# A change to a kernel

A Trainium2 kernel in raw Bass. Each change is traced through the code before it is run; then its result is given, and at the end why.

## The inputs

From the reference program:

~~~python
kernel_name = 'mk_gps_d1_gnn_r8_e2eb9b'
~~~

The reference program's inputs, by name, type and shape:

~~~text
x: float32 [6250, 256]
src: int32 [106250]
dst: int32 [106250]
edge_attr_64: float32 [106250, 64]
L0_gnn_u: float32 [64, 128]
L0_gnn_W1: float32 [448, 512]
L0_gnn_b1: float32 [512]
L0_gnn_W2: float32 [512, 256]
L0_gnn_b2: float32 [256]
L0_mix_Wq: float32 [4, 256, 256]
L0_mix_Wk: float32 [4, 256, 256]
L0_mix_Wv: float32 [4, 256, 256]
L0_mix_Wo: float32 [4, 256, 256]
L0_mix_bo: float32 [4, 256]
L0_mix_ln1_g: float32 [4, 256]
L0_mix_ln1_b: float32 [4, 256]
L0_mix_W1: float32 [4, 256, 1024]
L0_mix_b1: float32 [4, 1024]
L0_mix_W2: float32 [4, 1024, 256]
L0_mix_b2: float32 [4, 256]
L0_mix_ln2_g: float32 [4, 256]
L0_mix_ln2_b: float32 [4, 256]
L0_ffn_router_w: float32 [32, 256]
L0_ffn_router_b: float32 [32]
L0_ffn_W1: float32 [32, 256, 64]
L0_ffn_b1: float32 [32, 64]
L0_ffn_W2: float32 [32, 64, 256]
L0_ffn_b2: float32 [32, 256]
~~~

## The kernel

This version passes the check below. Parts that the changes do not touch are left out, as marked.

~~~python
from contextlib import ExitStack
import concourse.bass as bass
from concourse import mybir
F32 = mybir.dt.float32
F32R = mybir.dt.float32r
I32 = mybir.dt.int32
U32 = mybir.dt.uint32
ALU = mybir.AluOpType
ACT = mybir.ActivationFunctionType
AX = mybir.AxisListType.X
P = 125
TILES = 50
# ... lines 13 to 15 left out
GROUPS = TILES // PAIR
LAST = GROUPS - 1
GT = PAIR * P
N = P * TILES
LAYERS = 4
# ... lines 21 to 26 left out
ECOL = EDGES // P
ROW = EA + 1
SEG = 1024
SEGR = SEG // 128
ETILES = -(-EDGES // SEG)
ESEGS = ETILES + TILES - 1
# ... lines 33 to 48 left out
ROWS_LN = LAYERS * KC
NROW = 4 * ROWS_LN + LAYERS * FC + GHC + 1
# ... lines 51 to 53 left out
SPARE = ETILES * SEG - EDGES
SPARE_P = SPARE // 2
BROW = 33
XPIECE = 25
BLOCK_FIRST = (0, 4, 8, 12, 16, 20, 24)
BLOCK_LAST = (3, 7, 11, 15, 19, 23, 24)
BLOCKS = len(BLOCK_FIRST)
BLOCK_OF = [sum(g >= f for f in BLOCK_FIRST) - 1 for g in range(GROUPS)]
# ... lines 62 to 71 stand in the diff
def build(nc, x, src, edge_attr, u, gW1, gb1, gW2, gb2, Wq, Wk, Wv, Wo, bo, ln1_g, ln1_b, mW1, mb1, mW2, mb2,
          ln2_g, ln2_b, rw, rb, fW1, fb1, fW2, fb2, out):
    edges_sorted = nc.dram_tensor("edges_sorted", (ETILES * SEG, ROW), F32, kind="Internal").ap()
    tokens_sorted = nc.dram_tensor("tokens_sorted", (N, YROW), F32, kind="Internal").ap()
    queries = [nc.dram_tensor(f"queries{i}", (N, D), F32, kind="Internal").ap() for i in range(2)]
# ... lines 77 to 80 left out
    with ctx:
# ... lines 82 to 85 left out
        bank = [ctx.enter_context(nc.psum_tensor(f"bank{i}", [128, 512], F32)) for i in range(8)]
        PT, PQ, PQT, PM, PH0, PH1, PY, PS = bank
# ... lines 88 to 96 left out
        iota_seg = sb("iota_seg", [128, ESEGS])
        iota_part = sb("iota_part", [128, 1])
        ekind = sb("ekind", [128, ESEGS])
        ekind_i = sb("ekind_i", [1, ESEGS], I32)
        efirst_i = sb("efirst_i", [1, ESEGS], I32)
        segtmp = sb("segtmp", [1, ESEGS])
# ... lines 103 to 108 left out
        cmp = sb("cmp", [TILES, ESEGS])
# ... lines 110 to 142 left out
        xh2 = [sb(f"xh2_{i}", [P, PAIR, D], F32, layers) for i in range(XR)]
# ... lines 144 to 171 left out
        tile_of = stage[:, 1, :, :].rearrange("p c r -> p (c r)")[:, 0:ECOL]
        sorting = ExitStack()
        kmask = [sb(f"kmask{i}", [P, ECOL], F32, sorting) for i in range(2)]
# ... lines 175 to 245 left out
        def sems(names):
            return [ctx.enter_context(nc.semaphore(n)) for n in names.split()]
        src_loaded, rows_loaded, w_mix, w_1, w_2, w_b2 = sems("src_loaded rows_loaded w_mix w_1 w_2 w_b2")
        X_LOADED = [ctx.enter_context(nc.semaphore(f"x_loaded{i}")) for i in range(TILES // XPIECE)]
        gw_raw, gw_hi, gw_lo, rw_raw, f_w, attr0, attr1 = sems("gw_raw gw_hi gw_lo rw_raw f_w attr0 attr1")
# ... lines 251 to 257 stand in the diff
        w1_hi, w1_lo, w2_hi, w2_lo, b1_pe, b1_ready, b2_rows = sems("w1_hi w1_lo w2_hi w2_lo b1_pe b1_ready b2_rows")
        q_in, q_out, q_T, q_copied, a_prod, a_res = sems("q_in q_out q_T q_copied a_prod a_res")
        a_ve, a_root, a_xh, a_xT, a_hi, a_lo = sems("a_ve a_root a_xh a_xT a_hi a_lo")
        f_up, f_gelu, f_hi, f_lo, f_dn, f_res = sems("f_up f_gelu f_hi f_lo f_dn f_res")
        f_ve, f_root = sems("f_ve f_root")
        k_xh, k_xT, k_h, k_prod, k_copied = sems("k_xh k_xT k_h k_prod k_copied")
        s_prod, s_sub, s_exp, s_done = sems("s_prod s_sub s_exp s_done")
        x_norm, = sems("x_norm")
        m_pair, m_T, m_diag, m_fall, m_bc, m_copied, m_scale = sems("m_pair m_T m_diag m_fall m_bc m_copied m_scale")
        g_sub, g_exp, g_sum, g_prod, g_sumT, g_acc = sems("g_sub g_exp g_sum g_prod g_sumT g_acc")
        c_scaled, c_T, c_aff, c_vg, c_mask, c_out, c_ready = sems("c_scaled c_T c_aff c_vg c_mask c_out c_ready")
        S_IN = [ctx.enter_context(nc.semaphore(f"s_in{i}")) for i in range(RIN)]
        s_kb, s_oh, s_hi = sems("s_kb s_oh s_hi")
        s_lo, s_pe, s_add, s_ones = sems("s_lo s_pe s_add s_ones")
        gcol_pe, gcol_ready, n_in0, n_in1, n_xn, n_an, n_T = sems("gcol_pe gcol_ready n_in0 n_in1 n_xn n_an n_T")
        n_hi, n_lo, n_H, n_relu, n_hhi, n_hlo, n_Y, n_x, n_y = sems("n_hi n_lo n_H n_relu n_hhi n_hlo n_Y n_x n_y")
        n_z, n_zT, n_zTs, n_log, n_top, rw_T, rw_ready = sems("n_z n_zT n_zTs n_log n_top rw_T rw_ready")
        F_IN = [ctx.enter_context(nc.semaphore(f"f_in{i}")) for i in range(YIN)]
        f_bias, f_ones, f_scat, f_z, f_bT, f_bTs = sems("f_bias f_ones f_scat f_z f_bT f_bTs")
        f_T, f_zT, f_h, f_hs, f_hT, f_hTs, f_o = sems("f_T f_zT f_h f_hs f_hT f_hTs f_o")
        f_row, f_idx, f_out0, f_out1, f_out2 = sems("f_row f_idx f_out0 f_out1 f_out2")
# ... lines 279 to 295 left out
        def pipeline(depth, body):
            for i in range(GROUPS + depth):
                body(i, lambda d, i=i: 0 <= i - d < GROUPS)
        def segments(eng, depth, body):
            def step(q, r, live):
                body(live, lambda d: (YIN * q + (r - d), (r - d) % YIN, q if r >= d else q - 1,
                                      (r - d) % OUTS, YIN // OUTS * q + (r - d) // OUTS))
            for r in range(YIN):
                step(0, r, lambda d, r=r: d <= r)
            with eng.Fori(1, FSEGS // YIN) as q:
                for r in range(YIN):
                    step(q, r, lambda d: True)
            for r in range(depth):
                step(FSEGS // YIN, r, lambda d, r=r: d > r)
        ALL = LAYERS * GROUPS
        ALL_BLOCKS = LAYERS * BLOCKS
        def nth(l, g):
            return l * GROUPS + g
        def block(l, b):
            return l * BLOCKS + b
        def first_of_block(g):
            return g in BLOCK_FIRST
        def queries_free(l, g):
            return l * GROUPS if l == LAYERS else min(l * GROUPS + max(g, 0), l * GROUPS + GROUPS)
        def gcol(which, l, k):
            r = which * ROWS_LN + l * KC + k
# ... lines 322 to 329 stand in the diff
                    step(l, t)
                if l < LAYERS - 1:
                    drain(l)
        def scatter_plan():
            plan, done = {}, 0
            for l in range(LAYERS):
                for t in range(-1, GROUPS):
                    if l > 0 and t >= 0:
                        plan[l, t] = SCATTERS_STEP[l]
                plan[l, GROUPS] = (SCATTERS_DRAIN, 0) if l < LAYERS - 1 else (EDGES, 0)
# ... lines 340 to 359 left out
        def load_segment(eng, n, slot):
            first = eng.value_load(efirst_i[0:1, bass.ds(n, 1)], min_val=0, max_val=(ETILES - 1) * SEG)
# ... lines 362 to 364 left out
            eng.dma_start(rows_in[slot][:, :, :],
                          edges_sorted[bass.ds(first, SEG), :].rearrange("(p r) c -> p r c", r=SEGR)).then_inc(S_IN[slot], 16)
        block_ = ctx.enter_context(nc.Block())
        def sum_exponentials(eng, ops, l, g):
            m, b = nth(l, g), BLOCK_OF[g]
            eng.wait_ge(g_exp, m + 1)
            if first_of_block(g):
                if block(l, b):
                    eng.wait_ge(g_sumT, block(l, b))
# ... lines 374 to 378 left out
        def _(sp):
# ... lines 380 to 384 left out
            for a, n in ((ln1_g, ROWS_LN), (ln1_b, ROWS_LN), (ln2_g, ROWS_LN), (ln2_b, ROWS_LN), (mb1, LAYERS * FC)):
# ... lines 386 to 391 left out
            def load_mixer(l):
                sp.wait_ge(s_prod, l * GROUPS)
                sp.wait_ge(k_prod, l * GROUPS)
# ... lines 395 to 427 left out
            def attr_after(l, t):
                for lo, hi in SCATTER.get((l, t), ()):
# ... lines 430 to 432 left out
            def step(l, t):
                if 0 <= l and t + 2 < GROUPS:
                    load_queries(l, t + 2)
                if l < LAYERS - 1 and t >= 2:
                    store_queries(l + 1, t - 2)
                attr_after(l, t)
                if l >= 0 and t == -1:
                    if l < LAYERS - 1:
                        load_mixer(l + 1)
                    if l < LAYERS - 1:
                        load_up(l + 1)
            def drain(l):
                store_queries(l + 1, LAST - 1)
# ... lines 446 to 449 left out
                store_queries(l + 1, LAST)
                attr_after(l, GROUPS)
# ... lines 452 to 454 left out
            passes(step, drain)
            attr_after(LAYERS - 1, GROUPS)
# ... lines 457 to 472 left out
            with sp.Fori(1, ESEGS // RIN) as q:
                for slot in range(0, RIN, 2):
                    load_segment(sp, RIN * q + slot, slot)
            load_segment(sp, ESEGS - 1, 0)
            sp.wait_ge(s_lo, ESEGS)
            sp.wait_ge(s_kb, ESEGS)
# ... lines 479 to 483 left out
            sp.wait_ge(s_pe, ESEGS)
            sp.dma_start(fw2[0:EH, :].rearrange("p (e h) -> p e h", h=D), fW2.rearrange("e p h -> p e h")).then_inc(f_w, 16)
            sp.dma_start(fw2[EH:EH + 1, :], fb2.rearrange("(a e) h -> a (e h)", a=1)).then_inc(f_w, 16)
            with sp.Fori(1, GROUPS // 2) as q:
# ... lines 488 to 491 left out
            sp.wait_ge(n_x, 2 * (GROUPS - 2) - 1)
            sp.wait_ge(n_xn, GROUPS - 2)
            load_x(GROUPS - 1, 0)
            sp.wait_ge(n_top, 6 * GROUPS)
# ... lines 496 to 512 left out
        def _(pool):
# ... lines 514 to 523 left out
            nc.gpsimd.affine_select(out=ident[:, :], in_=ones[:, :], compare_op=ALU.is_equal, fill=0.0,
# ... lines 525 to 531 left out
            for tile, pattern, mult in ((iota_node, [[TILES, P]], 0), (iota_seg, [[1, ESEGS]], 0), (iota_part, [[1, 1]], 1)):
                nc.gpsimd.iota(tile[:, :], pattern=pattern, base=0, channel_multiplier=mult,
                               allow_small_or_imprecise_dtypes=True).then_inc(consts, 1)
            own = [0]
            def own_step(instruction):
                instruction.then_inc(p_step, 1)
                own[0] += 1
            own_step(nc.gpsimd.memset(stage[:, 0, :, EA:ROW], -1.0))
            pool.wait_ge(p_step, own[0])
            pool.dma_start(edges_sorted[EDGES:ETILES * SEG, :].rearrange("(p r) c -> p r c", r=SPARE // SPARE_P),
                           stage[0:SPARE_P, 0, 0:SPARE // SPARE_P, :]).then_inc(spare_written, 16)
            pool.wait_ge(spare_written, 16)
            nc.gpsimd.memset(pos_f, 0.0).then_inc(e_acc, 1)
            def root(ve, counted_ve, n, o, done):
                pool.wait_ge(counted_ve, n + 1)
                nc.gpsimd.tensor_tensor(o[:, :], ve[:, :], minus_half[:, :], ALU.pow).then_inc(done, 1)
            def attention_root(l, g):
                root(ve1, a_ve, nth(l, g), r1, a_root)
            def forward_root(l, g):
                root(ve2, f_ve, nth(l, g), r2, f_root)
# ... lines 552 to 557 stand in the diff
                pool.wait_ge(e_acc, b + 1)
                pool.wait_ge(p_step, own[0])
                nc.gpsimd.tensor_tensor(pos_f, pos_f, krank[slot][:, :], ALU.add).then_inc(e_acc, 1)
            def scatter(span):
                for i in range(*span):
                    c, j = i // CH, i % CH
                    slot = c % 2
                    if j == 0:
# ... lines 566 to 568 left out
                        pool.wait_ge(p_step, own[0])
                        pool.wait_ge(ATTR[slot], 16 * (c // 2 + 1))
                    nc.gpsimd.indirect_dma_start(
                        out=edges_sorted, out_offset=bass.IndirectOffsetOnAxis(ap=pos_i[:, i:i + 1], axis=0),
                        in_=stage[:, slot, j, :], in_offset=None).then_inc(SCATTERED[slot], 16)
            def step(l, t):
                before, after = SCATTER.get((l, t), ((0, 0), (0, 0)))
# ... lines 576 to 581 stand in the diff
                    attention_root(l, t + 1)
                if l < LAYERS - 1:
                    for g in WEIGH_AT.get(t, ()):
                        key_sum(l + 1, g)
                if l == 0 and t >= 0:
                    place(2 * t + 1, 1)
                scatter(after)
            def drain(l):
                if l >= 0:
                    forward_root(l, LAST)
                for g in range(BLOCK_FIRST[-2], GROUPS):
                    key_sum(l + 1, g)
                for span in SCATTER.get((l, GROUPS), ()):
                    scatter(span)
            passes(step, drain)
            for span in SCATTER[LAYERS - 1, GROUPS]:
# ... lines 598 to 601 left out
            def seg_low(n, slot, turn):
                loaded, used = counted(pool, 16 * turn + 16), counted(pool, n - 3)
                tile = ekind[:, bass.ds(n, 1)].to_broadcast((128, SEGR))
# ... lines 605 to 616 left out
            with pool.Fori(1, ESEGS // RIN) as q:
                for slot in range(RIN):
                    seg_low(RIN * q + slot, slot, q)
            seg_low(ESEGS - 1, 0, ESEGS // RIN)
# ... lines 621 to 642 left out
        def _(act):
# ... lines 644 to 649 left out
            def normalise_input(g):
                act.wait_ge(ln_stats, 1)
                act.wait_ge(k_xh, g + 1)
                for t in (PAIR * g, PAIR * g + 1):
                    a = ident_act(res_row(t), res_row(t), scale=xst[:, t, 0:1], bias=xst[:, t, 1:2])
                a.then_inc(x_norm, 1)
# ... lines 656 to 670 left out
            def copy_queries(l, g):
                n = nth(l, g)
                act.wait_ge(q_T, n + 1)
                if n:
                    act.wait_ge(a_prod, n)
                nc.scalar.copy(qT[:, :, :], chunks(PQT)).then_inc(q_copied, 1)
# ... lines 677 to 682 left out
            def key_affine(l, g):
                m = nth(l, g)
                act.wait_ge(k_xT, m + 1)
                if m:
                    act.wait_ge(s_prod, m)
                    act.wait_ge(k_prod, m)
                for k in range(KC):
                    a = ident_act(h2[:, k, :], chunks(PT)[:, k, :], scale=gcol(LN1_G, l, k), bias=gcol(LN1_B, l, k))
                a.then_inc(k_h, 1)
            def copy_keys(l, g):
                m = nth(l, g)
                act.wait_ge(k_prod, m + 1)
                if m >= KR:
                    act.wait_ge(g_sub, m - KR + 1)
                nc.scalar.copy(kr[m % KR][:, :, :], paired(PK)).then_inc(k_copied, 1)
            def exp_queries(l, g):
                act.wait_ge(s_sub, nth(l, g) + 1)
                nc.scalar.activation(qd[:, :, :], qd[:, :, :], ACT.Exp, scale=SCALE).then_inc(s_exp, 1)
            def exp_keys(l, g):
                m = nth(l, g)
                act.wait_ge(g_sub, m + 1)
                nc.scalar.activation(ek[m % 2][:, :, :], ek[m % 2][:, :, :], ACT.Exp, scale=SCALE).then_inc(g_exp, 1)
            def copy_max(l, b):
                act.wait_ge(m_bc, block(l, b) + 1)
                act.wait_ge(g_sub, nth(l, BLOCK_FIRST[b]))
                nc.scalar.copy(mbc[:, :], PK[0:P, D:2 * D]).then_inc(m_copied, 1)
            def exp_scale(l, b):
                if b > 0:
                    act.wait_ge(m_fall, (BLOCKS - 1) * l + b)
                    nc.scalar.activation(fexp_k[:, b % 2, :], fd[:, :], ACT.Exp, scale=SCALE).then_inc(m_scale, 1)
            def up_high(l):
                act.wait_ge(w_1, 16 * (l + 1))
                if l:
                    act.wait_ge(f_up, 4 * GROUPS * l)
                for k in range(KC):
                    a = ident_act(w1[0][:, k, :], raw[:, k * FF:(k + 1) * FF], scale=gcol(LN2_G, l, k))
                a.then_inc(w1_hi, 1)
            def down_high(l):
                act.wait_ge(w_2, 16 * (l + 1))
                if l:
                    act.wait_ge(f_dn, 4 * GROUPS * l)
# ... lines 724 to 761 stand in the diff
                copy_max(l + 1, BLOCKS - 2)
                exp_queries(l + 1, LAST - 1)
# ... lines 764 to 772 stand in the diff
                copy_max(l + 1, BLOCKS - 1)
                exp_scale(l + 1, BLOCKS - 1)
                exp_keys(l + 1, LAST)
                exp_queries(l + 1, LAST)
            passes(step, drain)
# ... lines 778 to 789 left out
            with act.Fori(1, ESEGS // RIN - 1) as q:
# ... lines 791 to 793 left out
            for n in range(ESEGS - 1 - RIN, ESEGS):
                seg_hi(n, n % RIN, n // RIN)
                if n + AHEAD < ESEGS - 1:
# ... lines 797 to 869 left out
            act.wait_ge(n_top, 6 * GROUPS)
# ... lines 871 to 875 left out
        def _(dve):
# ... lines 877 to 880 left out
            def step_(instruction):
                instruction.then_inc(v_step, 1)
                steps[0] += 1
            def stepped():
                dve.wait_ge(v_step, steps[0])
            def variance(st, w):
                two_mean, half_diff, m2, diff2, var_sum, var = (w[:, r, :] for r in range(6))
                stepped()
# ... lines 889 to 891 left out
                stepped()
                step_(nc.vector.tensor_tensor(diff2, half_diff, half_diff, ALU.mult))
                stepped()
                step_(nc.vector.scalar_tensor_tensor(out=var_sum, in0=diff2, scalar=D / 4.0, in1=m2, op0=ALU.mult, op1=ALU.add))
                stepped()
                step_(nc.vector.tensor_scalar(var, var_sum, 1.0 / D, EPS, ALU.mult, ALU.add))
            def newton(v, o, w, wi):
                stepped()
# ... lines 900 to 916 left out
            def kind_tables(nk, width, segs, kind, kind_int, first_int, turn, o):
# ... lines 918 to 936 left out
                nc.vector.tensor_scalar(cmp[0:nk, 0:segs], iota_seg[0:nk, 0:segs], kcol[0:nk, 1:2], None, ALU.is_ge).then_inc(sort_dve, 1)
# ... lines 938 to 941 left out
                nc.vector.tensor_tensor(segtmp[:, 0:segs], iota_seg[0:1, 0:segs], kind[0:1, 0:segs], ALU.subtract).then_inc(sort_dve, 1)
# ... lines 943 to 945 left out
            def count_edges(b):
                dve.wait_ge(r_cnt, b)
                nc.vector.tensor_scalar(scr[0][:, :], tile_of, iota_seg[0:P, b:b + 1], 0.0, ALU.is_equal, ALU.add,
                                        accum_out=cnt[:, b:b + 1]).then_inc(r_cnt, 1)
# ... lines 950 to 997 left out
            def attention_residual(l, g):
                n = nth(l, g)
                if l == 0:
                    dve.wait_ge(x_norm, g + 1)
                dve.wait_ge(a_prod, n + 1)
                nc.vector.tensor_tensor(pair(res, g), pair(res, g), paired(PMQ), ALU.add).then_inc(a_res, 1)
                statistics(g, a_res, bn1, mv1, ve1, n, a_ve)
            def attention_normalise(l, g):
                n = nth(l, g)
                dve.wait_ge(a_root, n + 1)
                if n:
                    dve.wait_ge(a_xT, n)
                normalise(xh1, g, mv1, r1).then_inc(a_xh, 1)
# ... lines 1011 to 1013 left out
            def hidden_low(l, g, c):
                dve.wait_ge(f_hi, 4 * nth(l, g) + c + 1)
                nc.vector.tensor_tensor(hidh[c % 2][1][:, :, :], hid[c % 2][:, :, :], f32(hidh[c % 2][0][:, :, :]),
                                        ALU.subtract).then_inc(f_lo, 1)
            def forward_residual(l, g):
                n = nth(l, g)
                dve.wait_ge(f_dn, 4 * n + 4)
                nc.vector.tensor_tensor(pair(res, g), pair(res, g), paired(PY), ALU.add).then_inc(f_res, 1)
                if l < LAYERS - 1:
                    statistics(g, f_res, bn2, mv2, ve2, n, f_ve)
            def key_normalise(l, g):
                m = nth(l, g)
                if m >= XR:
                    dve.wait_ge(g_prod, m - XR + 1)
                    dve.wait_ge(k_xT, m - XR + 1)
# ... lines 1029 to 1038 left out
            def key_max(l, g):
                m = nth(l, g)
                dve.wait_ge(k_copied, m + 1)
                if first_of_block(g):
                    step_(nc.vector.tensor_copy(kmax[:, :, :], kr[m % KR][:, :, :]))
                else:
                    dve.wait_ge(v_step, max_seen[0])
                    step_(nc.vector.tensor_tensor(kmax[:, :, :], kmax[:, :, :], kr[m % KR][:, :, :], ALU.max))
                max_seen[0] = steps[0]
            def block_max(l, b):
                n = block(l, b)
# ... lines 1050 to 1055 left out
                if b == 0:
                    step_(nc.vector.tensor_reduce(now, chunks(PK, KC, P), AX, ALU.max))
                    stepped()
                else:
                    before = mrun[:, 1 - b % 2, :]
                    step_(nc.vector.tensor_reduce(mnew[:, :], chunks(PK, KC, P), AX, ALU.max))
                    stepped()
                    step_(nc.vector.tensor_tensor(now, mnew[:, :], before, ALU.max))
                    stepped()
# ... lines 1065 to 1073 left out
            def subtract_max(l, g):
                m, b = nth(l, g), BLOCK_OF[g]
                dve.wait_ge(m_copied, block(l, b) + 1)
                if m >= 2:
                    dve.wait_ge(g_prod, m - 1)
                    dve.wait_ge(g_sum, m - 1)
                nc.vector.tensor_tensor(ek[m % 2][:, :, :], kr[m % KR][:, :, :], mbc[:, :].unsqueeze(1).to_broadcast((P, PAIR, D)),
                                        ALU.subtract).then_inc(g_sub, 1)
# ... lines 1082 to 1084 left out
            def add_block(l, b):
                n = block(l, b)
                dve.wait_ge(g_prod, nth(l, BLOCK_LAST[b]) + 1)
# ... lines 1088 to 1104 left out
            def softmax_queries(l, g):
                m = nth(l, g)
                dve.wait_ge(s_prod, m + 1)
                q3 = PMQ[0:P, :].rearrange("p (h d) -> p h d", d=DH)
                step_(nc.vector.tensor_reduce(qstat[:, 0, :], q3, AX, ALU.max))
                stepped()
                if m:
                    dve.wait_ge(s_done, m)
                nc.vector.tensor_tensor(qd[:, :, :].rearrange(heads, d=DH), q3,
                                        qstat[:, 0, :].unsqueeze(2).to_broadcast((P, PAIR * HEADS, DH)),
                                        ALU.subtract).then_inc(s_sub, 1)
            def finish_queries(l, g):
                m = nth(l, g)
                dve.wait_ge(s_exp, m + 1)
                step_(nc.vector.tensor_reduce(qstat[:, 1, :], qd[:, :, :].rearrange(heads, d=DH), AX, ALU.add))
                stepped()
                step_(nc.vector.reciprocal(qstat[:, 2, :], qstat[:, 1, :]))
                stepped()
                if m:
                    dve.wait_ge(q_out, 16 * m)
                nc.vector.tensor_tensor(qn[:, :, :].rearrange(heads, d=DH), qd[:, :, :].rearrange(heads, d=DH),
                                        qstat[:, 2, :].unsqueeze(2).to_broadcast((P, PAIR * HEADS, DH)),
                                        ALU.mult).then_inc(s_done, 1)
            def up_low(l):
                dve.wait_ge(b1_pe, l + 1)
                if l:
                    dve.wait_ge(f_gelu, 4 * GROUPS * l)
# ... lines 1132 to 1139 left out
                if l:
                    dve.wait_ge(f_dn, 4 * GROUPS * l)
# ... lines 1142 to 1145 left out
            def down_low(l):
                dve.wait_ge(w2_hi, l + 1)
                nc.vector.tensor_tensor(w2[1][:, :, :], raw[:, :].rearrange("p (k n) -> p k n", k=FC), f32(w2[0][:, :, :]),
                                        ALU.subtract).then_inc(w2_lo, 1)
            def context(l):
                dve.wait_ge(g_acc, block(l, BLOCKS - 1) + 1)
                step_(nc.vector.reciprocal(esrec[:, :], esacc[:, :]))
                stepped()
# ... lines 1154 to 1160 left out
                a.then_inc(c_aff, 1)
                dve.wait_ge(c_vg, l + 1)
                nc.vector.tensor_tensor(ct[:, :, :], chunks(PH1, KC, 128), blockmask[:, :].unsqueeze(1).to_broadcast((128, KC, 128)),
                                        ALU.mult).then_inc(c_mask, 1)
                dve.wait_ge(w_mix, 80 * (l + 1))
# ... lines 1166 to 1229 stand in the diff
                if l >= 0:
# ... lines 1231 to 1237 stand in the diff
                subtract_max(L, first + 1)
                finish_queries(L, LAST - 1)
                key_sum(L, first)
                key_sum(L, first + 1)
                subtract_max(L, first + 2)
                subtract_max(L, first + 3)
                key_max(L, LAST)
                block_max(L, BLOCKS - 1)
                key_sum(L, first + 2)
                key_sum(L, first + 3)
                softmax_queries(L, LAST)
                subtract_max(L, LAST)
                add_block(L, BLOCKS - 2)
                key_sum(L, LAST)
                if l == 0:
                    dve.wait_ge(e_acc, TILES + 1)
                    nc.vector.tensor_scalar(pos_i[:, :], pos_f, -1.0, None, ALU.add).then_inc(pos_ready, 1)
                finish_queries(L, LAST)
                add_block(L, BLOCKS - 1)
                context(L)
            passes(step, drain)
            forward_residual(LAYERS - 1, LAST)
# ... lines 1260 to 1263 left out
            def seg_tiles(n, count):
                _, tiles = nc.values_load_multi_w_load_instructions(
                    ekind_i[0:1, bass.ds(n, count)], engines=[mybir.EngineType.DVE], min_val=0, max_val=TILES - 1)
# ... lines 1267 to 1272 left out
            def seg_prep(n, slot):
# ... lines 1274 to 1276 left out
                nc.vector.tensor_tensor(oh[slot][:, :, :], iota_node[:, :].unsqueeze(1).to_broadcast((128, SEGR, P)),
                                        kb[:, slot, :].unsqueeze(2).to_broadcast((128, SEGR, P)), ALU.is_equal).then_inc(s_oh, 1)
# ... lines 1279 to 1282 left out
            with dve.Fori(1, ESEGS // 4) as q:
# ... lines 1284 to 1287 left out
            seg_prep(ESEGS - 1, 0)
            for n, tile in enumerate(seg_tiles(ESEGS - 3, 3), ESEGS - 3):
                seg_add(n, n % 4, tile)
            dve.wait_ge(s_add, ESEGS)
# ... lines 1292 to 1299 left out
            def graph(i, live):
                if live(4):
# ... lines 1302 to 1304 left out
                    add_rows(g, PY[0:P, :].rearrange("p (j d) -> p j d", j=PAIR), n_y)
# ... lines 1306 to 1336 left out
            with dve.Fori(0, GROUPS) as g:
# ... lines 1338 to 1352 left out
            dve.wait_ge(n_top, 6 * GROUPS)
            step_(nc.vector.tensor_copy(fexp[:, :], res[:, :, D + 3]))
            stepped()
# ... lines 1356 to 1361 left out
            step_(nc.vector.tensor_tensor(fmask[:, :, :], by_token(iota_seg[0:P, 0:EXP]), by_expert(fexp[:, :]), ALU.is_equal))
            stepped()
            nc.vector.tensor_reduce(cnt[:, 0:EXP], fmask[:, :, :], AX, ALU.add).then_inc(r_cnt, 1)
            step_(nc.vector.tensor_tensor_scan(flat(frank), ones[0:P, 0:1].to_broadcast((P, EXP * TILES)), flat(fmask), 0.0,
                                         ALU.mult, ALU.add))
            dve.wait_ge(r_cnt, TILES + 1)
            step_(nc.vector.tensor_tensor_scan(fbase[:, 0, :], ones[0:P, 0:EXP], cnt[:, 0:EXP], 0.0, ALU.mult, ALU.add))
            kind_tables(EXP, P, FSEGS, fkind, fkind_i, ffirst_i, 1, PS)
            stepped()
            step_(nc.vector.tensor_tensor(fbase[:, 1, :], base[:, 0:EXP], fbase[:, 0, :], ALU.subtract))
            stepped()
            step_(nc.vector.tensor_tensor(fbase[:, 0, :], fbase[:, 1, :], cnt[:, 0:EXP], ALU.add))
            stepped()
            stepped()
            step_(nc.vector.tensor_tensor(fprod[:, :, :], frank[:, :, :], by_token(fbase[:, 0, :]), ALU.add))
            stepped()
            step_(nc.vector.tensor_tensor(frank[:, :, :], fprod[:, :, :], fmask[:, :, :], ALU.mult))
            stepped()
            step_(nc.vector.tensor_reduce(fpos[:, :], frank[:, :, :].rearrange("p e t -> p t e"), AX, ALU.add))
            stepped()
            nc.vector.tensor_scalar(fpos_i[:, :], fpos[:, :], -1.0, None, ALU.add).then_inc(f_posi, 1)
            nc.vector.memset(hsT[EH:EH + 1, :], 1.0).then_inc(f_bias, 1)
            def expert(live, seg):
                if live(4):
# ... lines 1386 to 1395 left out
                    nc.vector.scalar_tensor_tensor(out=orow[oslot][:, :], in0=PY[0:P, 0:D], scalar=0.0, in1=y[:, 0:D],
# ... lines 1397 to 1402 left out
        def _(pe):
# ... lines 1404 to 1411 left out
            def count_kinds(nk, segs, turn, o):
                pe.wait_ge(r_cnt, TILES + turn)
                pe.wait_ge(cols_ready, 1)
                mm(o[0:P, 0:nk], tri[0:P, 0:P], cnt[:, 0:nk], True, True)
                mm(o[0:P, 64:64 + nk], ones[0:P, 0:P], cnt[:, 0:nk], True, True)
                mm(o[0:nk, 128:130], cnt[:, 0:nk], ones[0:P, 0:2], True, True).then_inc(sort_pe, 1)
                pe.wait_ge(sort_dve, SORT_DVE * turn + 5)
                mm(o[0:nk, 130:131], tri[0:nk, 0:nk], kcol[0:nk, 0:1], True, True).then_inc(sort_pe, 1)
                pe.wait_ge(sort_dve, SORT_DVE * turn + 10)
                pe.wait_ge(sort_dve, SORT_DVE * turn + 4)
                mm(o[:, 0:segs], ones[0:nk, :], cmp[0:nk, 0:segs], True, True).then_inc(sort_pe, 1)
            def transpose_queries(l, g):
                n = nth(l, g)
                pe.wait_ge(q_in, 16 * (n + 1))
                if n:
                    pe.wait_ge(q_copied, n)
                pe.wait_ge(g_acc, ALL_BLOCKS if l == LAYERS - 1 else block(l + 1, sum(s < g - 1 for s in SUM_AT)))
                transposes(chunks(PQT), qin, P).then_inc(q_T, 1)
            def attend(l, g):
                n = nth(l, g)
                pe.wait_ge(q_copied, n + 1)
                pe.wait_ge(c_ready, l + 1)
                pe.wait_ge(s_sub, ALL if l == LAYERS - 1 else nth(l + 1, max(g - 2, 0)))
                if n:
                    pe.wait_ge(a_res, n)
                for j in range(PAIR):
                    for k in range(KC):
                        a = mm(PMQ[0:P, j * D:(j + 1) * D], qT[:, k, j * P:(j + 1) * P], mmat[:, k, :], k == 0, k == KC - 1)
                a.then_inc(a_prod, 1)
            def attention_transpose(l, g):
# ... lines 1442 to 1445 left out
                pe.wait_ge(k_h, ALL if l == LAYERS - 1 else nth(l + 1, max(g - 1, 0)))
# ... lines 1447 to 1461 left out
            def down(l, g, c):
                n = nth(l, g)
                if c == 0:
# ... lines 1465 to 1469 left out
                    for j in range(PAIR):
                        mm(PY[0:P, j * D:(j + 1) * D], ones_r[:, :], b2row[:, :], j == 0, False)
                pe.wait_ge(f_lo, 4 * n + c + 1)
                for m in range(2):
                    for j in range(PAIR):
                        a = mm3(PY[0:P, j * D:(j + 1) * D], at(hidh[c % 2], slice(None), m, slice(j * P, (j + 1) * P)),
                                at(w2, slice(None), 2 * c + m, slice(None)), False, False)
                a.then_inc(f_dn, 1)
            def key_transpose(l, g):
                m = nth(l, g)
                pe.wait_ge(k_xh, m + 1)
                if l:
                    pe.wait_ge(a_lo, nth(l - 1, min(g + 1, LAST)) + 1)
                if m:
                    pe.wait_ge(k_h, m)
                transposes(chunks(PT), xh2[m % XR], P).then_inc(k_xT, 1)
            def keys(l, g):
                m = nth(l, g)
                pe.wait_ge(k_h, m + 1)
# ... lines 1489 to 1495 stand in the diff
                    for k in range(KC):
                        a = mm(PK[0:P, j * D:(j + 1) * D], h2[:, k, j * P:(j + 1) * P], wqk[:, k, 0:D], k == 0, k == KC - 1)
                a.then_inc(k_prod, 1)
            def queries_of(l, g):
                m = nth(l, g)
                if l:
                    pe.wait_ge(a_res, nth(l - 1, min(g + 2, LAST)) + 1)
                if m:
                    pe.wait_ge(s_sub, m)
                for j in range(PAIR):
                    for k in range(KC):
                        a = mm(PMQ[0:P, j * D:(j + 1) * D], h2[:, k, j * P:(j + 1) * P], wqk[:, k, D:2 * D], k == 0, k == KC - 1)
                a.then_inc(s_prod, 1)
            def max_transpose(l, b):
                pe.wait_ge(m_pair, block(l, b) + 1)
                for k in range(KC):
                    a = nc.tensor.transpose(PK[:, k * P:(k + 1) * P], km[:, k * 128:(k + 1) * 128], ident[0:P, 0:P])
                a.then_inc(m_T, 1)
            def max_broadcast(l, b):
                pe.wait_ge(m_diag, block(l, b) + 1)
                mm(PK[0:P, D:2 * D], ones[:, 0:P], dg[:, :, :].rearrange("p k n -> p (k n)"), True, True).then_inc(m_bc, 1)
            def weigh(l, g):
                m, b = nth(l, g), BLOCK_OF[g]
                pe.wait_ge(g_exp, m + 1)
                if first_of_block(g) and block(l, b):
                    pe.wait_ge(g_acc, block(l, b))
                for j in range(PAIR):
                    for h in range(KC):
                        a = mm(PG[:, h * D:(h + 1) * D], ek[m % 2][:, j, h * 128:(h + 1) * 128], xh2[m % XR][:, j, :],
                               first_of_block(g) and j == 0 and h == 0, False)
                a.then_inc(g_prod, 1)
            def sum_transpose(l, b, after):
                pe.wait_ge(g_sum, nth(l, BLOCK_LAST[b]) + 1)
                if block(l, b):
                    pe.wait_ge(g_acc, block(l, b))
                if l:
                    pe.wait_ge(q_copied, nth(l - 1, min(after + 1, LAST)) + 1)
                for h in range(KC):
                    for j in range(PAIR):
                        a = mm(PQT[:, 500 + 2 * h:502 + 2 * h], es[:, j, h * 128:(h + 1) * 128], ones[0:P, 0:2], j == 0, j == PAIR - 1)
                a.then_inc(g_sumT, 1)
            def up_bias(l):
                pe.wait_ge(w_1, 16 * (l + 1))
                if l:
                    pe.wait_ge(f_gelu, 4 * GROUPS * l)
# ... lines 1541 to 1544 left out
            def context(l):
# ... lines 1546 to 1553 left out
                    for k in range(KC):
                        a = mm(PH1[:, h * 128:(h + 1) * 128], raw_vo[:, 0, k, h * 128:(h + 1) * 128],
                               gn[:, k, h * 128:(h + 1) * 128], k == 0, k == KC - 1)
                a.then_inc(c_vg, 1)
                pe.wait_ge(c_mask, l + 1)
# ... lines 1559 to 1575 stand in the diff
                if later and t >= 1:
                    key_transpose(l + 1, t - 1)
                if forward:
# ... lines 1579 to 1597 stand in the diff
                    for g in WEIGH_AT.get(t, ()):
                        weigh(l + 1, g)
                if forward:
                    down(l, t, 3)
            def drain(l):
                L = l + 1
                first = BLOCK_FIRST[-2]
                max_transpose(L, BLOCKS - 2)
# ... lines 1606 to 1612 stand in the diff
                weigh(L, first + 2)
                weigh(L, first + 3)
                queries_of(L, LAST)
                max_transpose(L, BLOCKS - 1)
                max_broadcast(L, BLOCKS - 1)
                sum_transpose(L, BLOCKS - 2, LAST)
                weigh(L, LAST)
                sum_transpose(L, BLOCKS - 1, LAST)
                context(L)
            passes(step, drain)
# ... lines 1623 to 1633 left out
            with pe.Fori(1, ESEGS // 4) as q:
                for slot in range(4):
                    segment(4 * q + slot, slot)
            segment(ESEGS - 1, 0)
            pe.wait_ge(s_add, ESEGS)
# ... lines 1639 to 1649 left out
            def graph(i, live):
# ... lines 1651 to 1670 left out
                if live(3):
                    g = i - 3
                    pe.wait_ge(n_y, g)
                    for c in range(2):
                        pe.wait_ge(n_hlo, 2 * g + c + 1)
                        for m in range(2):
                            for j in range(PAIR):
                                a = mm3(PY[0:P, j * D:(j + 1) * D], at(ghh[c], slice(None), m, slice(j * P, (j + 1) * P)),
# ... lines 1679 to 1695 left out
            count_kinds(EXP, FSEGS, 1, PS)
            pe.wait_ge(f_w, 16 * 5)
            pe.wait_ge(f_bias, 1)
            def expert(live, seg):
                if live(4):
# ... lines 1701 to 1704 left out
                    mm(PY[0:P, 0:D], hsT[:, :], fw2[:, bass.ds(e * D, D)], True, True).then_inc(f_o, 1)
# ... lines 1706 to 1747 left out
~~~

## The check

Each version is built for the chip and then run in the instruction-level simulator with its race detector on. The run must end, and the outputs must be finite and agree with the reference within bounds. A version can fail by a data race, a semaphore race, a deadlock, NaN or inf, wrong values, a read of memory that it has not written, or a refusal by the build. The simulator fills memory that was never written with NaN and refuses most reads of bytes that still belong to an earlier tile.

## Change 1, to the kernel above

~~~diff
--- before.py
+++ after.py
@@ -62,10 +62,10 @@
 MAX_AT = {BLOCK_LAST[b] + 2: b for b in range(BLOCKS - 2)}
 WEIGH_AT = {**{6 + g: [g] for g in range(16)}, 22: [16, 17], 23: [18], 24: [19]}
 SUM_AT = {10: 0, 14: 1, 18: 2, 22: 3}
-XR = 6
+XR = 7
 KR = 5
-SCATTERS_DRAIN = 12
-SCATTERS_STEP = {1: (6, 5), 2: (6, 5), 3: (5, 4)}
+SCATTERS_DRAIN = 18
+SCATTERS_STEP = {1: (6, 6), 2: (6, 6), 3: (4, 4)}
 COUNT_EARLY = 22
 COUNT_STEP = 2
 TABLES_AT = 15
@@ -251,7 +251,7 @@
         consts, cols_T, cols_ready = sems("consts cols_T cols_ready")
         v_step, p_step = sems("v_step p_step")
         r_cnt, sort_pe = sems("r_cnt sort_pe")
-        e_rank, e_acc = sems("e_rank e_acc")
+        e_mask, e_rank, e_acc = sems("e_mask e_rank e_acc")
         sort_dve, r_table, pos_ready, f_posi = sems("sort_dve r_table pos_ready f_posi")
         scattered0, scattered1, spare_written = sems("scattered0 scattered1 spare_written")
         ln_stats, = sems("ln_stats")
@@ -322,8 +322,8 @@
             return cols[:, r:r + 1]
         LN1_G, LN1_B, LN2_G, LN2_B = range(4)
         def passes(step, drain):
-            for g in range(GROUPS - 1):
-                step(-1, g + 1)
+            for g in range(GROUPS):
+                step(-1, g)
             drain(-1)
             for l in range(LAYERS):
                 for t in range(-1, GROUPS):
@@ -552,6 +552,11 @@
             def key_sum(l, g):
                 if l < 2:
                     sum_exponentials(pool, nc.gpsimd, l, g)
+            def mark(b, slot):
+                if b == 0:
+                    pool.wait_ge(r_cnt, TILES)
+                pool.wait_ge(p_step, own[0])
+                nc.gpsimd.tensor_scalar(kmask[slot][:, :], tile_of, iota_seg[0:P, b:b + 1], None, ALU.is_equal).then_inc(e_mask, 1)
             def place(b, slot):
                 pool.wait_ge(e_rank, b + 1)
                 own_step(nc.gpsimd.tensor_tensor(krank[slot][:, :], krank[slot][:, :], kmask[slot][:, :], ALU.mult))
@@ -576,6 +581,8 @@
                 if 0 <= l < LAYERS - 1 and t >= 1:
                     forward_root(l, t - 1)
                 if l == 0 and t >= 0:
+                    mark(2 * t, 0)
+                    mark(2 * t + 1, 1)
                     place(2 * t, 0)
                 scatter(before)
                 if l >= 0 and t + 1 < GROUPS:
@@ -724,38 +731,50 @@
                 nc.scalar.copy(w2[0][:, :, :], raw[:, :].rearrange("p (k n) -> p k n", k=FC)).then_inc(w2_hi, 1)
             def warm_gelu():
                 nc.scalar.activation(gelu_warm[:, 1:2], gelu_warm[:, 0:1], ACT.Gelu)
+            def key_step(t):
+                if t >= 1:
+                    copy_keys(0, t - 1)
+                if t in MAX_AT:
+                    exp_scale(0, MAX_AT[t])
+                if t >= 2:
+                    exp_queries(0, t - 2)
+                for g in WEIGH_AT.get(t, ()):
+                    exp_keys(0, g)
+                key_affine(0, t)
+                normalise_input(t)
+                if t in MAX_AT:
+                    copy_max(0, MAX_AT[t])
             def step(l, t):
-                keys = l < LAYERS - 1
-                forward = l >= 0 and t >= 0
+                if l == -1:
+                    key_step(t)
+                    return
+                later = l < LAYERS - 1
+                forward = t >= 0
+                if t + 1 < GROUPS:
+                    copy_queries(l, t + 1)
+                if t == -1:
+                    down_high(l)
                 if forward:
                     gelu(l, t, 0)
                     gelu(l, t, 1)
-                if l >= 0 and t + 1 < GROUPS:
-                    copy_queries(l, t + 1)
-                if l >= 0 and t == -1:
-                    down_high(l)
-                if forward:
                     gelu(l, t, 2)
-                if l == -1:
-                    normalise_input(t - 1)
-                if keys and t >= 1:
+                if later and t >= 1:
                     key_affine(l + 1, t - 1)
                 if forward:
                     gelu(l, t, 3)
-                if keys and t in MAX_AT:
+                if later and t in MAX_AT:
                     copy_max(l + 1, MAX_AT[t])
-                if keys and t >= 2:
-                    exp_queries(l + 1, t - 2)
-                if keys and t in MAX_AT:
                     exp_scale(l + 1, MAX_AT[t])
-                if keys:
+                if later:
                     for g in WEIGH_AT.get(t, ()):
                         exp_keys(l + 1, g)
-                if keys and l >= 0 and t >= 2 and t < LAST:
+                if later and t >= 2:
+                    exp_queries(l + 1, t - 2)
+                if later and t >= 1:
+                    copy_keys(l + 1, t - 1)
+                if later and 2 <= t < LAST:
                     warm_gelu()
-                if keys and t >= 1:
-                    copy_keys(l + 1, t - 1)
-                if l >= 0 and t + 1 < GROUPS:
+                if t + 1 < GROUPS:
                     attention_high(l, t + 1)
             def drain(l):
                 up_high(l + 1)
@@ -764,9 +783,8 @@
                 exp_scale(l + 1, BLOCKS - 2)
                 exp_keys(l + 1, BLOCK_FIRST[-2])
                 exp_keys(l + 1, BLOCK_FIRST[-2] + 1)
-                if l == -1:
-                    normalise_input(LAST)
-                key_affine(l + 1, LAST)
+                if l >= 0:
+                    key_affine(l + 1, LAST)
                 exp_keys(l + 1, BLOCK_FIRST[-2] + 2)
                 exp_keys(l + 1, BLOCK_FIRST[-2] + 3)
                 copy_keys(l + 1, LAST)
@@ -1166,64 +1184,77 @@
                 dve.wait_ge(c_out, l + 1)
                 nc.vector.scalar_tensor_tensor(out=mmat[:, :, :], in0=bo_b[:, :].unsqueeze(1).to_broadcast((128, KC, D)),
                                                scalar=1.0 / HEADS, in1=chunks(PY, KC, D), op0=ALU.mult, op1=ALU.add).then_inc(c_ready, 1)
-            def kind_mask(b, slot):
+            def kind_rank(b, slot):
+                dve.wait_ge(e_mask, b + 1)
                 if b >= 2:
                     dve.wait_ge(e_acc, b)
-                step_(nc.vector.tensor_scalar(kmask[slot][:, :], tile_of, iota_seg[0:P, b:b + 1], None, ALU.is_equal))
-            def kind_rank(b, slot):
-                stepped()
                 nc.vector.tensor_tensor_scan(krank[slot][:, :], ones[0:P, 0:1].to_broadcast((P, ECOL)), kmask[slot][:, :],
                                              base[:, b:b + 1], ALU.mult, ALU.add).then_inc(e_rank, 1)
+            def key_step(t):
+                key_normalise(0, t)
+                if t in SUM_AT:
+                    add_block(0, SUM_AT[t])
+                for g in WEIGH_AT.get(t, ()):
+                    subtract_max(0, g)
+                if t >= 2:
+                    key_max(0, t - 2)
+                if t in MAX_AT:
+                    block_max(0, MAX_AT[t])
+                if t >= 2:
+                    finish_queries(0, t - 2)
+                if t >= 1:
+                    softmax_queries(0, t - 1)
+                for b in range(COUNT_EARLY + COUNT_STEP * t, min(COUNT_EARLY + COUNT_STEP * (t + 1), TILES)):
+                    count_edges(b)
+                if t == TABLES_AT:
+                    kind_tables(TILES, SEG, ESEGS, ekind, ekind_i, efirst_i, 0, PY)
             def step(l, t):
-                keys = l < LAYERS - 1
-                forward = l >= 0 and t >= 0
-                attention = l >= 0 and t + 1 < GROUPS
-                if forward and t >= 1:
+                if l == -1:
+                    key_step(t)
+                    return
+                later = l < LAYERS - 1
+                forward = t >= 0
+                attention = t + 1 < GROUPS
+                if t >= 1:
                     forward_residual(l, t - 1)
                 if forward:
                     hidden_low(l, t, 0)
-                if keys and t >= 1:
-                    key_normalise(l + 1, t - 1)
-                if keys and t in SUM_AT:
+                if later and t in SUM_AT:
                     add_block(l + 1, SUM_AT[t])
-                if keys:
+                if later:
                     for g in WEIGH_AT.get(t, ()):
                         subtract_max(l + 1, g)
                 if forward:
                     hidden_low(l, t, 1)
-                if l == 0 and t >= 0:
-                    kind_mask(2 * t, 0)
+                if later and t >= 1:
+                    key_normalise(l + 1, t - 1)
+                if attention:
+                    attention_residual(l, t + 1)
+                if t == -1:
+                    down_low(l)
+                if l == 0 and forward:
                     kind_rank(2 * t, 0)
-                if keys and t >= 2:
+                if later and t >= 2:
                     key_max(l + 1, t - 2)
-                if keys and t in MAX_AT:
+                if forward:
+                    hidden_low(l, t, 2)
+                if later and t in MAX_AT:
                     block_max(l + 1, MAX_AT[t])
                 if forward:
-                    hidden_low(l, t, 2)
                     hidden_low(l, t, 3)
                 if attention:
-                    attention_residual(l, t + 1)
-                if l >= 0 and t == -1:
-                    down_low(l)
-                if keys and t >= 2:
-                    finish_queries(l + 1, t - 2)
-                if keys:
+                    attention_normalise(l, t + 1)
+                if l == 0 and forward:
+                    kind_rank(2 * t + 1, 1)
+                if later:
                     for g in WEIGH_AT.get(t, ()):
                         key_sum(l + 1, g)
-                if attention:
-                    attention_normalise(l, t + 1)
-                if keys and t >= 1:
+                if later and t >= 2:
+                    finish_queries(l + 1, t - 2)
+                if later and t >= 1:
                     softmax_queries(l + 1, t - 1)
-                if l == 0 and t >= 0:
-                    kind_mask(2 * t + 1, 1)
-                    kind_rank(2 * t + 1, 1)
                 if attention:
                     attention_low(l, t + 1)
-                if l == -1:
-                    for b in range(COUNT_EARLY + COUNT_STEP * (t - 1), min(COUNT_EARLY + COUNT_STEP * t, TILES)):
-                        count_edges(b)
-                    if t == TABLES_AT:
-                        kind_tables(TILES, SEG, ESEGS, ekind, ekind_i, efirst_i, 0, PY)
             def drain(l):
                 L = l + 1
                 first = BLOCK_FIRST[-2]
@@ -1231,7 +1262,8 @@
                     forward_residual(l, LAST)
                 key_max(L, LAST - 1)
                 block_max(L, BLOCKS - 2)
-                key_normalise(L, LAST)
+                if l >= 0:
+                    key_normalise(L, LAST)
                 add_block(L, BLOCKS - 3)
                 up_low(l + 1)
                 subtract_max(L, first)
@@ -1489,7 +1521,7 @@
                 pe.wait_ge(w_mix, 80 * (l + 1))
                 if m:
                     pe.wait_ge(k_copied, m)
-                maxima = block(l, sum(e < g for e in BLOCK_LAST))
+                maxima = block(l, sum(e < (g - 1 if l == 0 and g < LAST else g) for e in BLOCK_LAST))
                 if maxima:
                     pe.wait_ge(m_copied, maxima)
                 for j in range(PAIR):
@@ -1559,17 +1591,38 @@
                 for h in range(KC):
                     a = mm(PY[:, h * D:(h + 1) * D], ct[:, h, :], raw_vo[:, 1, h, :], True, True)
                 a.then_inc(c_out, 1)
+            def key_step(t):
+                if t >= 1:
+                    keys(0, t - 1)
+                    queries_of(0, t - 1)
+                key_transpose(0, t)
+                if t in SUM_AT:
+                    sum_transpose(0, SUM_AT[t], t)
+                if t in MAX_AT:
+                    pe.wait_ge(k_copied, t)
+                    max_transpose(0, MAX_AT[t])
+                if t == TABLES_AT:
+                    count_kinds(TILES, ESEGS, 0, PY)
+                for g in WEIGH_AT.get(t, ()):
+                    weigh(0, g)
+                if t in MAX_AT:
+                    max_broadcast(0, MAX_AT[t])
             def step(l, t):
+                if l == -1:
+                    key_step(t)
+                    return
                 later = l < LAYERS - 1
-                forward = l >= 0 and t >= 0
-                attention = l >= 0 and t + 1 < GROUPS
+                forward = t >= 0
+                attention = t + 1 < GROUPS
+                if attention:
+                    transpose_queries(l, t + 1)
                 if forward:
                     up(l, t, 0)
                     up(l, t, 1)
-                if attention:
-                    transpose_queries(l, t + 1)
                 if later and t in SUM_AT:
                     sum_transpose(l + 1, SUM_AT[t], t)
+                if attention:
+                    attend(l, t + 1)
                 if forward:
                     up(l, t, 2)
                     down(l, t, 0)
@@ -1579,19 +1632,15 @@
                     up(l, t, 3)
                 if later and t in MAX_AT:
                     max_transpose(l + 1, MAX_AT[t])
-                if attention:
-                    attend(l, t + 1)
+                if forward:
+                    down(l, t, 1)
                 if later and t in MAX_AT:
                     max_broadcast(l + 1, MAX_AT[t])
                 if forward:
-                    down(l, t, 1)
+                    down(l, t, 2)
                 if later and t >= 1:
                     keys(l + 1, t - 1)
                     queries_of(l + 1, t - 1)
-                if l == -1 and t == TABLES_AT:
-                    count_kinds(TILES, ESEGS, 0, PY)
-                if forward:
-                    down(l, t, 2)
                 if attention:
                     attention_transpose(l, t + 1)
                 if later:
@@ -1606,7 +1655,8 @@
                 up_bias(l + 1)
                 max_broadcast(L, BLOCKS - 2)
                 sum_transpose(L, BLOCKS - 3, LAST)
-                key_transpose(L, LAST)
+                if l >= 0:
+                    key_transpose(L, LAST)
                 weigh(L, first)
                 weigh(L, first + 1)
                 keys(L, LAST)
~~~

### Trace

1. Hunks in order.
- Constants: `XR` 6→7 (one more `xh2` tile), `SCATTERS_DRAIN` 12→18, new `SCATTERS_STEP`.
- Semaphore `e_mask` is added.
- `passes` calls `step(-1, 0..24)` instead of `step(-1, 1..24)`.
- Pool: `mark` writes `kmask[slot]`, two calls per layer-0 step.
- ACT: `key_step`, and a reordered `step`; the drain drops two l=-1 calls.
- DVE: `kind_mask` is removed and `kind_rank` waits on `e_mask`; `key_step`, reordered `step`, drain guard.
- PE: `maxima` in `keys`, `key_step`, reordered `step`, drain guard. Banks PK, PMQ, PQT, PT, PY.

2. `kmask`. Does `mark(b)` overwrite a mask still being read? For b=2 (slot 0), the readers of mask 0 are the DVE scan and Pool's multiply. `place(0)` waited `e_rank` >= 1, so the scan is complete. The multiply is an `own_step`, and `mark` waits `pool.wait_ge(p_step, own[0])`. For b=49 the same holds with `place(47)`. The scan reads after `dve.wait_ge(e_mask, b + 1)`. Pool's multiply reads after `e_rank` >= b+1, which lies after that wait. Closed.

3. `krank`. `kind_rank(b)` waits `e_acc` >= b. The memset gives 1 and each `place` gives 1, so b means `place(b-2)` has added. Closed. `base` was written in pass -1, with many `stepped()` waits between. `tile_of` and `iota_seg` reach Pool through `r_cnt` >= 50. Operands are SBUF fp32 with a [P,1] scalar, so no PSUM is touched by Pool. All `e_mask` increments come from Pool; the Trainium skill gives each Q7 core strict FIFO, so the counts arrive in order.

4. Counting: `COUNT_EARLY + COUNT_STEP * t` gives 22,23 at t=0 and 48,49 at t=13. Every edge count precedes the tables at t=15. At t=15 PE's `count_kinds` waits for DVE's `kind_tables`, last in the DVE step. DVE before that needs `keys`/`queries_of(0,14)`, issued earlier in PE's step. There is no cycle.

5. `XR` = 7. `key_normalise(0,t)` needs `g_prod` >= t-6, which is `weigh(0,t-7)`, at PE step t-1. Trip t=7: `weigh(0,0)` at step 6. Trip t=22: `weigh` 15 at step 21; t=24: `weigh` 17 at step 22. For later layers `key_normalise(l+1,t-1)` needs `weigh` t-8, an even earlier step. Closed. The added tile is one [P, PAIR, D] block; the total cannot be formed since most allocations are left out.

6. PK in pass -1. PE step 5: `keys(0,4)` comes before `max_transpose(0,0)`. Would `keys` wait for a maximum not yet made? For g=4 the new count is e < 3, none; g=5 gives e < 4, one. So step 6 waits for `copy_max(0,0)` of step 5. `max_transpose` overwrites PK only after `pe.wait_ge(k_copied, t)` = 5, that is `copy_keys(0,4)`, first in ACT's step 5. For g=23: e < 22 gives 5, `copy_max` 4 at step 21. For g=24 the full count is 6, and block 5 is broadcast in the drain before `keys(L, LAST)`. Closed.

7. Pass -1 cycles at t=9. ACT: `copy_keys(0,8)` needs `keys(0,8)`, first on PE. `exp_scale(0,1)` needs DVE's `block_max`, which needs `max_transpose`, which needs `k_copied` 9 (already given). `exp_keys(0,3)` needs `subtract_max(0,3)`, earlier on DVE. `key_affine(0,9)` needs `key_transpose(0,9)`, before PE's `max_transpose`. `copy_max` needs `max_broadcast`, last on PE after `weigh(0,3)`; `exp_keys` precedes it on ACT. DVE's `finish_queries(0,7)` needs `exp_queries(0,7)`, before ACT's wait for `max_broadcast`. No cycle.
At t=10 `add_block(0,0)` waits for `sum_transpose`; PE before it needs only `key_normalise(0,10)` from DVE step 10. `weigh(0,4)` follows and gets `g_acc` 1. Closed.

8. `key_affine` now precedes `normalise_input`, which held the `ln_stats` wait. It reads PT after `k_xT`, following `k_xh`. The producer and ACT prologue waits for `cols` are left out; the printed lines show no earlier use left bare. `normalise_input` still waits `k_xh` g+1 before rewriting `res`.

9. Layer steps, PMQ. `attend(l,t+1)` moved forward. It waits `s_sub` >= nth(l+1,t-1), that is `softmax_queries(l+1,t-2)` of DVE step t-1. `queries_of(l+1,t-1)` waits `a_res` for t+1. The next `attend` waits `softmax` t-1. Alternation is kept, t=0 and t=24 included.
PQT: `sum_transpose` waits `q_copied` for t+1, now ACT's first call. The next `transpose_queries` waits `g_acc` over s < t+1. Closed.

10. Layer-step cycles, t=9. PE `max_transpose` needs `m_pair`, DVE after `hidden_low` 2, which needs `gelu` 2, needing `up` 2 and at most `down` 0: both earlier on PE. ACT's `gelu` 3 may need `down` 1, which follows `max_transpose` and needs only `hidden_low` 1. `max_broadcast` needs `block_max`, before `hidden_low` 3. `keys` needs `copy_max`, which ACT reaches after `gelu` 3. `copy_keys` follows `copy_max`. `attention_transpose` needs `attention_normalise`, before `finish_queries` on DVE; `softmax` then has `s_prod`. `attention_low` needs `attention_high`, last on ACT, whose inputs are already issued. No cycle.

11. Pool in layer 0: `place(2t)` needs `kind_rank(2t)`, which needs `mark`, both issued before. DVE before it needs `forward_root(0,t-1)`, first on Pool. `attention_root(t+1)` follows; `kind_rank(2t+1)` is after `attention_normalise` and needs `place(2t-1)` from the previous step. `place(2t+1)` is last. Closed.

12. Scatter. `finish_queries` now follows `attention_normalise`, which needs `attention_root`, which follows `scatter(before)`. SP's `store_queries(l+1,t-2)` precedes `attr_after(l,t)`. Could `scatter(before)` wait for a load issued in the same SP step? That would be a cycle. The body of `attr_after` (430 to 432) is left out. The name and the two-slot `stage` fit a load made after a chunk is scattered, needed only a chunk later; then SP step t needs Pool step t, and Pool step t+1 or later needs SP step t, with no cycle. This stays an open point. The drain span runs after all `key_sum` calls; the `(EDGES, 0)` span takes any remainder.

13. Drain with l=-1: group 24 was normalised, transposed and affined in step 24, so the guards remove exact duplicates; `keys(L, LAST)` finds `k_h` = 25. For l >= 0 the calls remain.

14. The riskiest new access is PE's `max_transpose` over PK after `keys` in pass -1, closed by `pe.wait_ge(k_copied, t)` with the new `maxima`. The handover of `kmask` to Pool is closed by `p_step`, `e_mask` and `e_rank`. What remains is the unseen attribute load order and the unseen space total. The forecast is a pass, with a hang from step 12 as the main alternative.

Verdict before the run: it passes the check (chance of passing: 73 in 100).

### Result

The version passed the check. It also gave the right result on a Trainium2 chip.

## Why change 1 passed

A near version deadlocked:

~~~text
DeadlockException: Deadlock detected!
simulate(): machine quiescent with 9 timeline(s) still parked — deadlock:
  Core 0: DVE waits for PE, PE waits for DVE.
  The program has branches, so an instruction said to be still to come may never run.
  Core 0: DVE is stuck at I-12303 (EventSemaphore, just before kernel.py:1051): g_prod (Sem180) is 0 and must be >= 1. PE I-20234 (Matmult, kernel.py:282) would add 1, but comes 8 instructions after I-20225, where PE is stuck; 99 more instructions would add to it.
[cut]
~~~

From that version to this one:

~~~diff
--- before.py
+++ after.py
@@ -63,5 +63,5 @@
 WEIGH_AT = {**{6 + g: [g] for g in range(16)}, 22: [16, 17], 23: [18], 24: [19]}
 SUM_AT = {10: 0, 14: 1, 18: 2, 22: 3}
-XR = 6
+XR = 7
 KR = 5
 SCATTERS_DRAIN = 18
~~~

The tightest place is the reuse of the `xh2` ring. `key_step(t)` on DVE now opens with `key_normalise(0, t)`, so each group is normalised one step earlier than by the old `key_normalise(l + 1, t - 1)`. It waits `dve.wait_ge(g_prod, m - XR + 1)`.

With `XR = 7` the first such wait is m = 7, for g_prod >= 1. `weigh(0,0)` supplies it at PE step 6 (`WEIGH_AT` starts `6 + g`), one step before.

With `XR = 6` the first wait is m = 6, also for g_prod >= 1. PE step 6 issues `key_transpose(0, 6)` before `weigh(0, 0)`, and that transpose waits `k_xh` >= 7, which `key_normalise(0, 6)` gives. The two queues wait on each other. The message names DVE stuck with g_prod at 0 needing 1, the matmul that would add it 8 instructions behind PE's stop at I-20225. PE's own wait is cut; it is likely the `k_xh` one.

The earlier kernel held with six tiles because normalisation ran a step later: group t-1 at step t needed weigh t-7, issued at step t-1. The deciding rule is from the code: an engine cannot reach an increment behind its own blocked wait.

The trace in hindsight. The forecast was right. Step 5 decided it: "t=7: `weigh(0,0)` at step 6" recounts correctly, as do weigh 15 at step 21 and weigh 17 at step 22. It did not try six tiles, and step 14 ranked the PK access as riskiest rather than this ring.

Step 12 rested on a guess about the left-out `attr_after` body, step 8 on the left-out prologue, and step 10 on "may" for left-out gelu and up bodies. The result settles the doubts about a hang and about space for this version.

To carry over. When a ring's producer is moved a step earlier relative to its consumer, recompute at the first reuse whether the freeing increment is issued before the consuming engine's wait on that producer; here one step earlier needed one more slot.
